# Causal mask moved from TensorE into the VectorE row-maximum pass, with exponentials computed in place in SBUF; constants, buffers and the cost model trimmed to match

A Trainium2 kernel in raw Bass, reviewed for correctness before it was run.

## The reference

~~~python
import numpy as np
import jax
import jax.numpy as jnp
def _softmax(x, axis=-1):
    return jax.nn.softmax(x, axis=axis)
def _gelu(x):
    return jax.nn.gelu(x, approximate=True)
def _silu(x):
    return jax.nn.silu(x)
def _sigmoid(x):
    return jax.nn.sigmoid(x)
def _layernorm(x, axis=-1, eps=1e-05):
    m = jnp.mean(x, axis=axis, keepdims=True)
    v = jnp.var(x, axis=axis, keepdims=True)
    return (x - m) / jnp.sqrt(v + eps)
def _scatter_add(tgt, idx, src, axis=0):
    return tgt.at[idx].add(src)
def _segment_sum(src, seg, n):
    return jax.ops.segment_sum(src, seg, n)
kernel_name = 'mk_seq_postln_d1_jaxref_r4_8d1ddb'
def setup_inputs(seed: int=0):
    np.random.seed(seed)
    _w = jnp.asarray
    def _L0_attn_setup():
        import jax, jax.numpy as jnp
        import numpy as np
        import math
        D = 512
        H = 16
        KV = 4
        DH = D // H
        REP = H // KV
        LAMBDA_INIT = 0.8 - 0.6 * math.exp(-0.3 * 0)
        ROPE_BASE = 10000.0
        EPS = 1e-05
        def _rope(x, cos, sin):
            x1, x2 = (x[..., ::2], x[..., 1::2])
            c = cos[None, None]
            s = sin[None, None]
            o1 = x1 * c - x2 * s
            o2 = x1 * s + x2 * c
            return jnp.stack([o1, o2], axis=-1).reshape(x.shape)
        def _forward(x, Wq, Wk, Wv, Wo, lambda_q1, lambda_k1, lambda_q2, lambda_k2, gn_w, gn_b):
            B, T, _ = x.shape
            q = (x @ Wq).reshape(B, T, H, 2 * DH).transpose(0, 2, 1, 3)
            k = (x @ Wk).reshape(B, T, KV, 2 * DH).transpose(0, 2, 1, 3)
            v = (x @ Wv).reshape(B, T, KV, 2 * DH).transpose(0, 2, 1, 3)
            q1, q2 = (q[..., :DH], q[..., DH:])
            k1, k2 = (k[..., :DH], k[..., DH:])
            inv = 1.0 / ROPE_BASE ** (jnp.arange(0, DH, 2, dtype=jnp.float32) / DH)
            freqs = jnp.arange(T, dtype=jnp.float32)[:, None] * inv[None, :]
            cos, sin = (jnp.cos(freqs), jnp.sin(freqs))
            q1, q2 = (_rope(q1, cos, sin), _rope(q2, cos, sin))
            k1, k2 = (_rope(k1, cos, sin), _rope(k2, cos, sin))
            k1 = jnp.repeat(k1, REP, axis=1)
            k2 = jnp.repeat(k2, REP, axis=1)
            v = jnp.repeat(v, REP, axis=1)
            mask = jnp.triu(jnp.full((T, T), -jnp.inf, dtype=x.dtype), k=1)[None, None]
            scale = 1.0 / math.sqrt(DH)
            s1 = jnp.einsum('bhtd,bhsd->bhts', q1, k1) * scale + mask
            s2 = jnp.einsum('bhtd,bhsd->bhts', q2, k2) * scale + mask
            a1 = jax.nn.softmax(s1, axis=-1)
            a2 = jax.nn.softmax(s2, axis=-1)
            lam = jnp.exp(jnp.sum(lambda_q1 * lambda_k1)) - jnp.exp(jnp.sum(lambda_q2 * lambda_k2)) + LAMBDA_INIT
            diff = a1 - lam * a2
            out = jnp.einsum('bhts,bhsd->bhtd', diff, v)
            out = out.transpose(0, 2, 1, 3)
            mean = jnp.mean(out, axis=(1, 3), keepdims=True)
            var = jnp.var(out, axis=(1, 3), keepdims=True)
            out = (out - mean) * jax.lax.rsqrt(var + EPS)
            out = out * gn_w.reshape(1, 1, H, 2 * DH) + gn_b.reshape(1, 1, H, 2 * DH)
            out = out.reshape(B, T, 2 * H * DH) * (1.0 - LAMBDA_INIT)
            return out @ Wo
        key = jax.random.key(seed)
        ks = jax.random.split(key, 12)
        B, T = (1, 512)
        s = 0.02
        return {'x': jax.random.normal(ks[0], (B, T, D), jnp.float32), 'Wq': jax.random.normal(ks[1], (D, 2 * H * DH), jnp.float32) * s, 'Wk': jax.random.normal(ks[2], (D, 2 * KV * DH), jnp.float32) * s, 'Wv': jax.random.normal(ks[3], (D, 2 * KV * DH), jnp.float32) * s, 'Wo': jax.random.normal(ks[4], (2 * H * DH, D), jnp.float32) * s, 'lambda_q1': jax.random.normal(ks[5], (DH,), jnp.float32) * 0.1, 'lambda_k1': jax.random.normal(ks[6], (DH,), jnp.float32) * 0.1, 'lambda_q2': jax.random.normal(ks[7], (DH,), jnp.float32) * 0.1, 'lambda_k2': jax.random.normal(ks[8], (DH,), jnp.float32) * 0.1, 'gn_w': jnp.ones((2 * H * DH,), jnp.float32), 'gn_b': jnp.zeros((2 * H * DH,), jnp.float32)}
    _L0_attn_in = _L0_attn_setup()
    def _L0_ffn_setup():
        import jax, jax.numpy as jnp
        import numpy as np
        D_MODEL = 512
        D_EXPERT = 2048
        EPS = 1e-08
        def ternary_quant(w):
            scale = jnp.mean(jnp.abs(w)) + EPS
            q = jnp.clip(jnp.round(w / scale), -1.0, 1.0) * scale
            return w + jax.lax.stop_gradient(q - w)
        key = jax.random.key(seed)
        k_x, k_up, k_gate, k_down = jax.random.split(key, 4)
        std_in = 1.0 / np.sqrt(D_MODEL)
        std_exp = 1.0 / np.sqrt(D_EXPERT)
        return {'x': jax.random.normal(k_x, (4, 512, D_MODEL), dtype=jnp.float32), 'W_up': jax.random.normal(k_up, (D_EXPERT, D_MODEL), dtype=jnp.float32) * std_in, 'W_gate': jax.random.normal(k_gate, (D_EXPERT, D_MODEL), dtype=jnp.float32) * std_in, 'W_down': jax.random.normal(k_down, (D_MODEL, D_EXPERT), dtype=jnp.float32) * std_exp}
    _L0_ffn_in = _L0_ffn_setup()
    _d = {'L0_attn_x': _L0_attn_in['x'], 'L0_attn_Wq': _L0_attn_in['Wq'], 'L0_attn_Wk': _L0_attn_in['Wk'], 'L0_attn_Wv': _L0_attn_in['Wv'], 'L0_attn_Wo': _L0_attn_in['Wo'], 'L0_attn_lambda_q1': _L0_attn_in['lambda_q1'], 'L0_attn_lambda_k1': _L0_attn_in['lambda_k1'], 'L0_attn_lambda_q2': _L0_attn_in['lambda_q2'], 'L0_attn_lambda_k2': _L0_attn_in['lambda_k2'], 'L0_attn_gn_w': _L0_attn_in['gn_w'], 'L0_attn_gn_b': _L0_attn_in['gn_b'], 'L0_ffn_W_up': _L0_ffn_in['W_up'], 'L0_ffn_W_gate': _L0_ffn_in['W_gate'], 'L0_ffn_W_down': _L0_ffn_in['W_down']}
    _x0 = _d['L0_attn_x']
    _d['L0_attn_x'] = jax.random.normal(jax.random.fold_in(jax.random.key(seed), 1), (4, 1024, 512), dtype=_x0.dtype)
    del _x0
    return _d
def reference(L0_attn_x, L0_attn_Wq, L0_attn_Wk, L0_attn_Wv, L0_attn_Wo, L0_attn_lambda_q1, L0_attn_lambda_k1, L0_attn_lambda_q2, L0_attn_lambda_k2, L0_attn_gn_w, L0_attn_gn_b, L0_ffn_W_up, L0_ffn_W_gate, L0_ffn_W_down):
    def _L0_attn_ref(x, Wq, Wk, Wv, Wo, lambda_q1, lambda_k1, lambda_q2, lambda_k2, gn_w, gn_b):
        import jax, jax.numpy as jnp
        import numpy as np
        import math
        D = 512
        H = 16
        KV = 4
        DH = D // H
        REP = H // KV
        LAMBDA_INIT = 0.8 - 0.6 * math.exp(-0.3 * 0)
        ROPE_BASE = 10000.0
        EPS = 1e-05
        def _rope(x, cos, sin):
            x1, x2 = (x[..., ::2], x[..., 1::2])
            c = cos[None, None]
            s = sin[None, None]
            o1 = x1 * c - x2 * s
            o2 = x1 * s + x2 * c
            return jnp.stack([o1, o2], axis=-1).reshape(x.shape)
        def _forward(x, Wq, Wk, Wv, Wo, lambda_q1, lambda_k1, lambda_q2, lambda_k2, gn_w, gn_b):
            B, T, _ = x.shape
            q = (x @ Wq).reshape(B, T, H, 2 * DH).transpose(0, 2, 1, 3)
            k = (x @ Wk).reshape(B, T, KV, 2 * DH).transpose(0, 2, 1, 3)
            v = (x @ Wv).reshape(B, T, KV, 2 * DH).transpose(0, 2, 1, 3)
            q1, q2 = (q[..., :DH], q[..., DH:])
            k1, k2 = (k[..., :DH], k[..., DH:])
            inv = 1.0 / ROPE_BASE ** (jnp.arange(0, DH, 2, dtype=jnp.float32) / DH)
            freqs = jnp.arange(T, dtype=jnp.float32)[:, None] * inv[None, :]
            cos, sin = (jnp.cos(freqs), jnp.sin(freqs))
            q1, q2 = (_rope(q1, cos, sin), _rope(q2, cos, sin))
            k1, k2 = (_rope(k1, cos, sin), _rope(k2, cos, sin))
            k1 = jnp.repeat(k1, REP, axis=1)
            k2 = jnp.repeat(k2, REP, axis=1)
            v = jnp.repeat(v, REP, axis=1)
            mask = jnp.triu(jnp.full((T, T), -jnp.inf, dtype=x.dtype), k=1)[None, None]
            scale = 1.0 / math.sqrt(DH)
            s1 = jnp.einsum('bhtd,bhsd->bhts', q1, k1) * scale + mask
            s2 = jnp.einsum('bhtd,bhsd->bhts', q2, k2) * scale + mask
            a1 = jax.nn.softmax(s1, axis=-1)
            a2 = jax.nn.softmax(s2, axis=-1)
            lam = jnp.exp(jnp.sum(lambda_q1 * lambda_k1)) - jnp.exp(jnp.sum(lambda_q2 * lambda_k2)) + LAMBDA_INIT
            diff = a1 - lam * a2
            out = jnp.einsum('bhts,bhsd->bhtd', diff, v)
            out = out.transpose(0, 2, 1, 3)
            mean = jnp.mean(out, axis=(1, 3), keepdims=True)
            var = jnp.var(out, axis=(1, 3), keepdims=True)
            out = (out - mean) * jax.lax.rsqrt(var + EPS)
            out = out * gn_w.reshape(1, 1, H, 2 * DH) + gn_b.reshape(1, 1, H, 2 * DH)
            out = out.reshape(B, T, 2 * H * DH) * (1.0 - LAMBDA_INIT)
            return out @ Wo
        return _forward(x, Wq, Wk, Wv, Wo, lambda_q1, lambda_k1, lambda_q2, lambda_k2, gn_w, gn_b)
    def _L0_ffn_ref(x, W_up, W_gate, W_down):
        import jax, jax.numpy as jnp
        import numpy as np
        D_MODEL = 512
        D_EXPERT = 2048
        EPS = 1e-08
        def ternary_quant(w):
            scale = jnp.mean(jnp.abs(w)) + EPS
            q = jnp.clip(jnp.round(w / scale), -1.0, 1.0) * scale
            return w + jax.lax.stop_gradient(q - w)
        wu = ternary_quant(W_up)
        wg = ternary_quant(W_gate)
        wd = ternary_quant(W_down)
        up = jnp.einsum('bsd,ed->bse', x, wu)
        gate = jnp.einsum('bsd,ed->bse', x, wg)
        hidden = jax.nn.silu(up) * gate
        return jnp.einsum('bse,de->bsd', hidden, wd)
    x = L0_attn_x
    x = _layernorm(x + _L0_attn_ref(x, L0_attn_Wq, L0_attn_Wk, L0_attn_Wv, L0_attn_Wo, L0_attn_lambda_q1, L0_attn_lambda_k1, L0_attn_lambda_q2, L0_attn_lambda_k2, L0_attn_gn_w, L0_attn_gn_b), axis=-1)
    x = _layernorm(x + _L0_ffn_ref(x, L0_ffn_W_up, L0_ffn_W_gate, L0_ffn_W_down), axis=-1)
    return x
_drawn_inputs = setup_inputs
def setup_inputs(seed=0):
    import zlib
    import numpy as np
    out = dict(_drawn_inputs(seed))
    spreads = {'L0_attn_gn_w': (1.0, 0.2), 'L0_attn_gn_b': (0.0, 0.1)}
    factors = {'L0_attn_lambda_q1': 6.016,
     'L0_attn_lambda_k1': 8.0,
     'L0_attn_lambda_q2': 25.311,
     'L0_attn_lambda_k2': 200.0}
    for name, (base, spread) in spreads.items():
        noise = np.random.default_rng([zlib.crc32(name.encode()), seed]).standard_normal(out[name].shape)
        drawn = base * np.exp(spread * noise) if base else spread * noise
        out[name] = jnp.asarray(drawn.astype(out[name].dtype))
    for name, factor in factors.items():
        out[name] = (out[name] * factor).astype(out[name].dtype)
    return out
~~~

## The kernel before

This version passed the check below.

Parts that the change does not touch are left out, as marked.

~~~python
import math
from collections import namedtuple
from contextlib import ExitStack
import numpy as np
import concourse.bass as bass
from concourse import mybir
F32, F32R, F16, BF16 = mybir.dt.float32, mybir.dt.float32r, mybir.dt.float16, mybir.dt.bfloat16
F8, I32 = mybir.dt.float8e4, mybir.dt.int32
ACT = mybir.ActivationFunctionType
ALU = mybir.AluOpType
AX = mybir.AxisListType
B, T, D = 4, 1024, 512
H, KV, DH = 16, 4, 32
E = 2048
P = 128
NT = T // P
DC = D // P
EB = E // P
BANK = 512
HALF_D = DH // 2
LAMBDA_INIT = 0.8 - 0.6 * math.exp(-0.3 * 0)
KEEP = 1.0 - LAMBDA_INIT
LN_EPS = 1e-5
TERNARY_EPS = 1e-8
NEG = -3.0e38
HI_BITS = -4096
XS = 1024.0
HS = 8.0
SCALE = 1.0 / math.sqrt(DH)
NH = B * H * NT
DUOS = NH // 2
CHUNKS = NH // 16
STEP = namedtuple("STEP", "b c t r duo")
T_ORDER = (7, 0, 6, 1, 5, 2, 4, 3)
# ... lines 35 to 37 left out
STEPS = [step_of(n) for n in range(NH)]
def heads_of(duo):
    n = 4 * (duo // 2) + duo % 2
    return n, n + 2
def turns(n):
    return STEPS[n].t // 4 + 1
TURN = {}
# ... lines 45 to 49 left out
SCORE_AFTER = {}
# ... lines 51 to 56 left out
JOB = namedtuple("JOB", "kind b h i j")
UNITS = ("k", "v", "q0", "q1", "q2", "q3")
ALL = ("v", "k", "q0", "q1", "q2", "q3")
PASSES = [(0, 0, ALL[:3]), (0, 1, ALL), (0, 0, ALL[3:])] + [(b, h, ALL) for b in range(1, B) for h in range(2)]
WLOADS = [(p, b, h, u) for p, (b, h, units) in enumerate(PASSES) for u in units]
PIECES = {"xT": 1, "E": 2, "O": 2, "V": 2, "wo": 4, "x1T": 1, "up": 1, "gate": 1, "y": 2}
COST = {"xT": 0.44, "E": 1.72, "O": 1.72, "V": 1.72, "wo": 1.72, "x1T": 0.44, "up": 1.73, "gate": 1.73, "y": 1.73}
# ... lines 64 to 83 left out
            out.append(JOB("x1T", b, 0, k - 3, 0))
    for ch in range(2):
        for eh in range(2):
            for eb in range(8):
                out += [JOB("up", b, ch, 8 * eh + eb, 0), JOB("gate", b, ch, 8 * eh + eb, 0)]
            out += [JOB("y", b, ch, eh, j) for j in range(4)]
    return out
def score_cost(n):
    t = STEPS[n].t
    return 0.0533 * (t + 1) + 0.1 * (1 + (t >= 4)) + 0.067
def step_cost(n):
    c = 0.0
    for k in (n, n + 1):
        if 0 <= k < NH:
            c += score_cost(k)
    if 0 <= n - LAG < NH:
        c += 0.109 * (STEPS[n - LAG].t + 1) + 0.05
    if n % 2 == 0 and 0 <= (n - 6) // 2 < DUOS:
        c += 0.22 * (STEPS[heads_of((n - 6) // 2)[0]].t + 1) + 0.35
    return c
LAG = 3
STEP_TIME = (3.2, 4.05, 4.05, 4.0)
PROJECT_BY = 390
# ... lines 107 to 196 left out
JOBS, END, AT, LEAD = lay_out()
NST = max(len(AT) + 8, LEAD + NH + 40)
AT += [[] for _ in range(NST - len(AT))]
INDEX = {job: k for k, job in enumerate(JOBS)}
ENDED = [[] for _ in range(NST + 8)]
for _k, _st in enumerate(END):
    ENDED[_st].append(_k)
ROT = {k: i for i, k in enumerate([k for k, j in enumerate(JOBS) if j.kind == "O"])}
ROT_OF = {(JOBS[k].b, JOBS[k].h, JOBS[k].j): i for k, i in ROT.items()}
XT = {k: i for i, k in enumerate([k for k, j in enumerate(JOBS) if j.kind == "xT"])}
VJ = {k: i for i, k in enumerate([k for k, j in enumerate(JOBS) if j.kind == "V"])}
X1T = {k: i for i, k in enumerate([k for k, j in enumerate(JOBS) if j.kind == "x1T"])}
HID = {k: i for i, k in enumerate([k for k, j in enumerate(JOBS) if j.kind == "gate"])}
UP = {k: i for i, k in enumerate([k for k, j in enumerate(JOBS) if j.kind == "up"])}
XT_JOB = sorted(XT)
LN = {k: i for i, k in enumerate([k for k, j in enumerate(JOBS) if j.kind == "wo" or j.kind == "y" and j.i == 1])}
LN1 = {(JOBS[k].b, JOBS[k].i): i for k, i in LN.items() if JOBS[k].kind == "wo"}
WLAST = [max(k for k, j in enumerate(JOBS) if j.kind in "EOV" and j.i == w) for w in range(len(WLOADS))]
# ... lines 215 to 217 left out
Y_LAST = [INDEX[JOB("y", b, 1, 1, 3)] for b in range(B)]
NTH = 4
PREP = 24
ABS_STEP = {4 + 2 * i: i for i in range(PREP)}
TOTAL_STEP = 54
NEG_STEP = {60 + 2 * i: i for i in range(PREP)}
TERN_STEP = {61 + 2 * i: i for i in range(PREP)}
def layer_kernel(nc, x, w_proj, wo, lams_in, gn, w_up, w_gate, w_down, rope, out):
# ... lines 226 to 229 left out
    dq = nc.dram_tensor("dq", (B, 4, 2, DH, 8, T), F32, kind="Internal").ap()
    dk = nc.dram_tensor("dk", (B, 2, DH, 8, T), F32, kind="Internal").ap()
    dv = nc.dram_tensor("dv", (B, NT, P, 256), F32, kind="Internal").ap()
    da = nc.dram_tensor("da", (B, 8, P, T), F32, kind="Internal").ap()
    ctx = ExitStack()
    with ctx:
        def sb(name, shape, dt=F32):
            return ctx.enter_context(nc.sbuf_tensor(name, shape, dt))
        def sem(name):
            return ctx.enter_context(nc.semaphore(name))
        up_t = sb("up_t", [P, DC, E], F8)
        gate_t = sb("gate_t", [P, DC, E], F8)
        down_t = sb("down_t", [P, EB, D], F8)
        ident = sb("ident", [P, P])
        ident_b = sb("ident_b", [P, P], BF16)
        mask_b = sb("mask_b", [P, P], BF16)
        blk64 = sb("blk64", [P, P])
        gn_sb = sb("gn_sb", [P, 2, 8])
        neglam = sb("neglam", [P, 1])
        mhalf = sb("mhalf", [P, 1])
        k_tanh = sb("k_tanh", [P, 1])
        k_out = sb("k_out", [P, 1])
        xs = sb("xs", [P, 2, D])
        xT = sb("xT", [P, DC, BANK])
        wr = sb("wr", [P, 2, DC, 256])
# ... lines 255 to 263 left out
        e2_long = sb("e2_long", [P, T])
        e2_short = sb("e2_short", [P, BANK])
        nmax = sb("nmax", [P, 8])
        lsum = sb("lsum", [P, 4, 2])
        linv = sb("linv", [P, 8, 2])
        coef = sb("coef", [P, 2])
        dt_long = sb("dt_long", [P, 2, NT, P])
        dt_short = sb("dt_short", [P, 3, NT // 2, P])
        r_sb = sb("r_sb", [P, P])
        wide = sb("wide", [P, 4, 2, 64])
        ra = sb("ra", [P, 2, T])
        gst = sb("gst", [P, 2, 6])
        gmv = sb("gmv", [P, 2])
        gsm = sb("gsm", [P, 8])
        at_sb = sb("at_sb", [P, 2, 8, P])
        with ExitStack() as once:
            wo_sb = once.enter_context(nc.sbuf_tensor("wo_sb", [P, 8, D], F32))
        with ExitStack() as once:
            wt = once.enter_context(nc.sbuf_tensor("wt", [P, 4, T], F32))
# ... lines 283 to 289 left out
        lrs = sb("lrs", [P, 4])
        absum = sb("absum", [P, 3, 8])
        atot = sb("atot", [P, 3])
        wscale = sb("wscale", [P, 3])
        thr = sb("thr", [P, 3, 2])
        kk = sb("kk", [P, 2])
        ones = th[:, 0, 0:P]
        lamv = th[:, 1, 0:4 * DH].rearrange("p (a b d) -> p a b d", a=2, b=2)
        lamp = th[:, 1, 4 * DH:6 * DH].rearrange("p (a d) -> p a d", a=2)
        lams = sb("lams", [P, 2])
        lame = sb("lame", [P, 2])
        S = [ctx.enter_context(nc.psum_tensor(f"S{m}", [P, 2, BANK], F32)) for m in range(2)]
        F = [ctx.enter_context(nc.psum_tensor(f"F{m}", [P, BANK], F32)) for m in range(2)]
        TB = ctx.enter_context(nc.psum_tensor("TB", [P, BANK], F32))
        PV = ctx.enter_context(nc.psum_tensor("PV", [P, BANK], F32))
        s_xin = [sem(f"s_xin{k}") for k in range(2)]
        s_win = [sem(f"s_win{k}") for k in range(2)]
        s_qin = [sem(f"s_qin{k}") for k in range(4)]
        s_kin = [sem(f"s_kin{k}") for k in range(2)]
        s_vin = [sem(f"s_vin{k}") for k in range(2)]
# ... lines 310 to 354 left out
        s_wide = sem("s_wide")
        s_rcopy = sem("s_rcopy")
        s_pvfree = sem("s_pvfree")
        s_gmv = sem("s_gmv")
        s_gm = sem("s_gm")
        s_rv = sem("s_rv")
        s_gv = sem("s_gv")
        s_gve = sem("s_gve")
        s_norm = sem("s_norm")
        N_CONST = 10
        def freed(eng, k):
            eng.wait_ge(s_ffree[k % 2], k // 2 + 1)
        def bank_of(n, m):
            t = STEPS[n].t
            w = (t + 1) * P
            if t >= 4:
                return S[m][:, :, 0:w // 2]
            return S[m][:, n // 2 % 2:n // 2 % 2 + 1, 0:w]
        def e1_of(n):
            return e1_short[:, n // 2 % 2, :] if n % 2 else e1_long[:, n // 2 % 2, :]
        def e2_of(n):
            return e2_short if n % 2 else e2_long
        def dt_of(n):
            return dt_short[:, n // 2 % 3, :, :] if n % 2 else dt_long[:, n // 2 % 2, :, :]
        def gn_step(n, lag):
            c, at = divmod(n - lag, 16)
            return c if at == 0 and 0 <= c < CHUNKS else None
        def ended(st, kinds):
            return [k for k in ENDED[st] if JOBS[k].kind in kinds] if st >= 0 else []
        block = ctx.enter_context(nc.Block())
        @block.sync
        def _(sp):
# ... lines 387 to 398 left out
            def load_q(duo):
# ... lines 400 to 402 left out
                if duo >= 4:
                    sp.wait_ge(s_score, 2 * heads_of(duo - 4)[1] + 2)
                at = 4 * (c % 2)
                src = dq[b, c // 2, :, :, at:at + 4, t * P:(t + 1) * P].rearrange("a d m t -> (a d) m t")
                for half in range(2):
                    sp.dma_start(qstk[64 * half:64 * half + 64, duo % 4, :, :], src).then_inc(s_qin[duo % 4], 16)
            def load_k(g):
                b, kv = divmod(g, KV)
                sp.wait_ge(s_hlst, 16 * (ROT_OF[b, 1, 0] + 1))
                if g >= 2:
                    sp.wait_ge(s_score, 64 * (g - 1))
                for part in range(4):
                    src = dk[b, part // 2, :, 2 * kv:2 * kv + 2, :]
                    sp.dma_start(kstk[32 * part:32 * part + 32, g % 2, :, :], src).then_inc(s_kin[g % 2], 16)
            def load_v(g):
                b, kv = divmod(g, KV)
                sp.wait_ge(s_vst, 16 * 4 * (b + 1))
                if g >= 2:
                    sp.wait_ge(s_pv, 16 * (g - 1))
                sp.dma_start(vkv[:, g % 2, :, :], dv[b, :, :, 64 * kv:64 * kv + 64].rearrange("t p d -> p t d"))\
                    .then_inc(s_vin[g % 2], 16)
# ... lines 424 to 426 left out
            def load_a(i):
                b, k = divmod(i, NT)
                if k == 0:
                    for slot in range(2):
                        sp.wait_ge(s_rast[slot], 16 * 4 * (b + 1))
                if i >= 2:
                    b2, k2 = divmod(i - 2, NT)
# ... lines 434 to 505 left out
        def _(pe):
            def turn(n, half):
                at = TURN[n, half]
                if half == 0:
                    pe.wait_ge(s_comb, n + 1)
                if at:
                    pe.wait_ge(s_tbfree, at)
                for k in range(min(4, STEPS[n].t + 1 - 4 * half)):
                    col = (4 * half + k) * P
                    last = nc.tensor.transpose(TB[:, k * P:(k + 1) * P], e1_of(n)[:, col:col + P], ident[:, :])
                last.then_inc(s_tb, 1)
            def scores(n, m):
                b, c, t, r, duo = STEPS[n]
                g = n // 32
                if r == 0 and m == 0:
                    pe.wait_ge(s_qin[duo % 4], 32 * (duo // 4 + 1))
                if n % 32 == 0 and m == 0:
                    pe.wait_ge(s_kin[g % 2], 64 * (g // 2 + 1))
                if SCORE_AFTER[2 * n + m]:
                    pe.wait_ge(s_exp, SCORE_AFTER[2 * n + m])
                slot = bank_of(n, m)
                parts, w = slot.shape[1], slot.shape[2]
                for h in range(parts):
                    nc.tensor.matmul(slot[:, h, :], qstk[:, duo % 4, 2 * r + m, :].bitcast(F32R),
                                     kstk[:, g % 2, m, h * w:(h + 1) * w].bitcast(F32R),
                                     start=True, stop=h < parts - 1)
                nc.tensor.matmul(slot[:, parts - 1, w - P:w], ident_b[:, :], mask_b[:, :], start=False, stop=True)\
                    .then_inc(s_score, 1)
            def values(duo):
                first, second = heads_of(duo)
                t = STEPS[first].t
                g = duo // 16
                if duo % 16 == 0:
                    pe.wait_ge(s_vin[g % 2], 16 * (g // 2 + 1))
                pe.wait_ge(s_tbfree, TURN[second, turns(second) - 1] + 1)
                if duo:
                    pe.wait_ge(s_pvfree, duo)
                for kb in range(t + 1):
                    for r, n in enumerate((first, second)):
                        nc.tensor.matmul(PV[64 * r:64 * r + 64, 0:P], vkv[:, g % 2, kb, :], dt_of(n)[:, kb, :],
                                         start=kb == 0, stop=kb == t)
                pe.wait_ge(s_wide, duo + 1)
                nc.tensor.transpose(PV[:, P:2 * P], wide[:, duo % 4, :, :].rearrange("p r d -> p (r d)"), ident[:, :])\
                    .then_inc(s_pv, 1)
            def fill(k, piece):
                job = JOBS[k]
                bank = F[k % 2]
                last_piece = piece == PIECES[job.kind] - 1
                if piece == 0 and k >= 2:
                    freed(pe, k - 2)
                if job.kind == "xT":
                    i = XT[k]
                    pe.wait_ge(s_xin[i % 2], 16 * (i // 2 + 1))
                    for c in range(DC):
                        last = nc.tensor.transpose(bank[:, c * P:(c + 1) * P], xs[:, i % 2, c * P:(c + 1) * P], ident[:, :])
                elif job.kind in ("E", "O"):
                    if piece == 0:
                        freed(pe, x_turned(job.i, 3))
                        pe.wait_ge(s_win[job.i % 2], 16 * (job.i // 2 + 1))
                    at = 0 if job.kind == "E" else P
                    for c in range(2 * piece, 2 * piece + 2):
                        last = nc.tensor.matmul(bank[:, :], wr[:, job.i % 2, c, at:at + P], xT[:, c, :],
                                                start=c == 0, stop=c == DC - 1)
                elif job.kind == "V":
                    if piece == 0:
                        freed(pe, x_turned(job.i, 2 * job.j + 1))
                        pe.wait_ge(s_win[job.i % 2], 16 * (job.i // 2 + 1))
                    at = (2 * job.j + piece) * P
                    for c in range(DC):
                        last = nc.tensor.matmul(bank[:, piece * 256:(piece + 1) * 256], xT[:, c, at:at + P],
                                                wr[:, job.i % 2, c, :], start=c == 0, stop=c == DC - 1)
                elif job.kind == "wo":
                    i = 8 * job.b + job.i
                    if piece == 0:
                        if job.i == 0:
                            pe.wait_ge(s_wo, 16 * 8 * (job.b + 1))
                        pe.wait_ge(s_ain[i % 2], 16 * (i // 2 + 1))
                    for c in range(2 * piece, 2 * piece + 2):
                        last = nc.tensor.matmul(bank[:, :], at_sb[:, i % 2, c, :], wo_sb[:, c, :], start=c == 0, stop=c == 7)
                elif job.kind == "x1T":
                    pe.wait_ge(s_ln, LN1[job.b, job.i] + 1)
                    for c in range(DC):
                        last = nc.tensor.transpose(bank[:, c * P:(c + 1) * P], x1[:, job.i, c * P:(c + 1) * P], ident[:, :])
                elif job.kind in ("up", "gate"):
                    if job.kind == "up" and job.i == 0:
                        freed(pe, INDEX[JOB("x1T", job.b, 0, 4 * job.h + 3, 0)])
                        if job.b == 0 and job.h == 0:
                            pe.wait_ge(s_tern, PREP)
                    w = up_t if job.kind == "up" else gate_t
                    for c in range(DC):
# ... lines 596 to 599 left out
                else:
                    f = HID[INDEX[JOB("gate", job.b, job.h, 8 * job.i, 0)]]
                    for e in range(4 * piece, 4 * piece + 4):
                        if job.j == 0:
                            pe.wait_ge(s_hlo, f + e + 1)
                        for part in range(2):
                            last = nc.tensor.matmul(bank[:, :], hid[:, part, e, job.j * P:(job.j + 1) * P],
                                                    down_t[:, 8 * job.i + e, :], start=e == 0 and part == 0,
                                                    stop=e == 7 and part == 1)
                if last_piece:
                    last.then_inc(s_ffull, 1)
            pe.wait_ge(s_const, N_CONST)
            for st in range(NST):
                n = st - LEAD
# ... lines 614 to 627 left out
                if chunk is not None:
                    pe.wait_ge(s_gmv, chunk + 1)
                    nc.tensor.matmul(PV[:, 256:257], blk64[:, :], gmv[:, 0:1], start=True, stop=True).then_inc(s_gm, 1)
                chunk = gn_step(n, 26)
                if chunk is not None:
                    pe.wait_ge(s_rv, chunk + 1)
                    nc.tensor.matmul(PV[:, 257:258], blk64[:, :], gsm[:, 2:3], start=True, stop=True).then_inc(s_gv, 1)
                if n == TOTAL_STEP:
                    pe.wait_ge(s_atot, 1)
                    nc.tensor.matmul(PV[:, 260:263], ones, atot[:, :], start=True, stop=True).then_inc(s_tot, 1)
                if n % 2 == 0 and 0 <= (n - 6) // 2 < DUOS:
                    values((n - 6) // 2)
# ... lines 640 to 642 left out
                    scores(n + 1, 0)
        @block.scalar
        def _(act):
            def evict(n, half):
                blocks = min(4, STEPS[n].t + 1 - 4 * half)
                act.wait_ge(s_tb, TURN[n, half] + 1)
                nc.scalar.activation(dt_of(n)[:, 4 * half:4 * half + blocks, :].rearrange("p k q -> p (k q)"),
                                     TB[:, 0:blocks * P], ACT.Copy).then_inc(s_tbfree, 1)
            def exponent(n, m):
                slot = bank_of(n, m)
                parts, w = slot.shape[1], slot.shape[2]
                e = (e1_of(n), e2_of(n))[m][:, 0:parts * w]
                u = 2 * n + m
                act.wait_ge(s_negmax, u + 1)
                nc.scalar.activation(e.rearrange("p (h w) -> p h w", h=parts), slot, ACT.Exp, bias=nmax[:, u % 8:u % 8 + 1],
                                     scale=1.0, accum_out=lsum[:, n % 4, m:m + 1]).then_inc(s_exp, 1)
            def load_x(i):
                p, j = divmod(i, 4)
                b, h, _ = PASSES[p]
                if i >= 2:
                    act.wait_ge(s_ffull, XT_JOB[i - 2] + 1)
                act.dma_start(xs[:, i % 2, :], x_tiles[8 * b + 4 * h + j]).then_inc(s_xin[i % 2], 16)
            def load_w(i):
                if i >= 2:
                    act.wait_ge(s_ffull, WLAST[i - 2] + 1)
                act.dma_start(wr[:, i % 2, :, :], w_proj[UNITS.index(WLOADS[i][3])]).then_inc(s_win[i % 2], 16)
            def empty(k):
# ... lines 670 to 685 left out
                else:
# ... lines 687 to 689 left out
                    if f >= NTH:
                        act.wait_ge(s_hlo, f - NTH + 1)
                    nc.scalar.activation(th[:, f % NTH, :], bank[:, :], ACT.Tanh, scale=k_tanh[:, :]).then_inc(s_th, 1)
            def hidden_high(k):
                f = HID[k]
                freed(act, k)
                nc.scalar.activation(hid[:, 0, JOBS[k].i % 8, :], th[:, f % NTH, :], ACT.Copy).then_inc(s_hhi, 1)
            load_x(0)
            load_w(0)
            load_x(1)
            act.dma_start(lamv[:, :, :, :], lams_in.rearrange("(o a) b d -> o a b d", o=1)
                          .broadcast_to((P, 2, 2, DH))).then_inc(s_lamin, 16)
            act.dma_start(gn_sb[:, :, :], gn).then_inc(s_gn, 16)
            act.dma_start(cs[:, :, :], rope).then_inc(s_cs, 16)
            load_w(1)
            act.wait_ge(s_lam, 1)
            nc.scalar.activation(lame[:, :], lams[:, :], ACT.Exp).then_inc(s_lamexp, 1)
            for st in range(NST):
                n = st - LEAD
                duo = (n - 7) // 2
                if n % 2 and 0 <= duo < DUOS:
                    act.wait_ge(s_pv, duo + 1)
                    if duo:
                        act.wait_ge(s_pvfree, duo)
                    nc.scalar.activation(r_sb[:, :], PV[:, P:2 * P], ACT.Copy).then_inc(s_rcopy, 1)
                for k in ended(st - 1, ("xT", "V", "x1T", "up")):
                    empty(k)
# ... lines 717 to 739 left out
        def _(pool):
            done = [0]
            def link(ins):
                done[0] += 1
                ins.then_inc(s_plink, 1)
                pool.wait_ge(s_plink, done[0])
            made = [0]
            def const(ins):
                made[0] += 1
                ins.then_inc(s_const, 1)
                pool.wait_ge(s_const, made[0])
            for m in (ident, ident_b, mask_b, blk64):
                const(nc.gpsimd.memset(m[:, :], 0.0))
            const(nc.gpsimd.memset(ones, 1.0))
            const(nc.gpsimd.memset(blk64[0:64, 0:64], 1.0 / 64))
            const(nc.gpsimd.memset(blk64[64:128, 64:128], 1.0 / 64))
            for m in (ident, ident_b):
                const(nc.gpsimd.affine_select(out=m[:, :], in_=m[:, :], compare_op=ALU.not_equal, fill=1.0, base=0,
                                              pattern=[[-1, P]], channel_multiplier=1))
            const(nc.gpsimd.affine_select(out=mask_b[:, :], in_=mask_b[:, :], compare_op=ALU.is_ge, fill=NEG, base=0,
                                          pattern=[[-1, P]], channel_multiplier=1))
            assert made[0] == N_CONST
            link(nc.gpsimd.memset(mhalf[:, :], -0.5))
            pool.wait_ge(s_gn, 16)
            link(nc.gpsimd.tensor_scalar(gn_sb[:, :, :], gn_sb[:, :, :], KEEP, None, ALU.mult))
            for st in range(NST):
                n = st - LEAD
                if 0 <= n - 1 < NH:
                    if n == 1:
                        pool.wait_ge(s_neglam, 1)
                    k = n - 1
                    pool.wait_ge(s_linv, n)
                    nc.gpsimd.tensor_scalar(coef[:, k % 2:k % 2 + 1], lsum[:, k % 4, 0:1], linv[:, k % 8, 1:2],
                                            neglam[:, :], ALU.mult, ALU.mult).then_inc(s_coef, 1)
                    if STEPS[k].r:
                        duo = STEPS[k].duo
                        if duo >= 4:
                            pool.wait_ge(s_pv, duo - 3)
                        nc.gpsimd.tensor_copy(wide[:, duo % 4, :, :], linv[:, (k - 2) % 8:k % 8 + 1:2, 0:1]
                                              .broadcast_to((P, 2, 64))).then_inc(s_wide, 1)
                for k in ended(st - 2, ("gate",)):
                    f = HID[k]
                    eb = JOBS[k].i % 8
                    pool.wait_ge(s_hhi, f + 1)
                    nc.gpsimd.tensor_tensor(hid[:, 1, eb, :], th[:, f % NTH, :], hid[:, 0, eb, :], ALU.subtract)\
                        .then_inc(s_hlo, 1)
                for k in ended(st - 1, ("wo", "y")):
                    if k in LN:
                        i = LN[k]
                        pool.wait_ge(s_var, i + 1)
                        veps = lmv[:, i % 4, 1:2]
                        link(nc.gpsimd.tensor_scalar(veps, veps, LN_EPS, None, ALU.add))
                        nc.gpsimd.tensor_tensor(lrs[:, i % 4:i % 4 + 1], veps, mhalf[:, :], ALU.pow).then_inc(s_rstd, 1)
                for k in ended(st - 1, ("O",)):
                    freed(pool, k)
                    nc.gpsimd.tensor_tensor(t4[:, 0, :], t4[:, 0, :], t4[:, 2, :], ALU.subtract)
                    nc.gpsimd.tensor_tensor(t4[:, 1, :], t4[:, 1, :], t4[:, 3, :], ALU.add).then_inc(s_rot, 1)
                for k in ended(st - 2, ("O",)):
                    pool.wait_ge(s_hi, ROT[k] + 1)
                    nc.gpsimd.tensor_tensor(hl[:, 2:4, :], t4[:, 0:2, :], hl[:, 0:2, :], ALU.subtract).then_inc(s_lo, 1)
                chunk = gn_step(n, 28)
                if chunk is not None:
                    c = chunk % 8
                    pool.wait_ge(s_gve, chunk + 1)
                    link(nc.gpsimd.tensor_tensor(gsm[:, 4:5], gsm[:, 3:4], mhalf[:, :], ALU.pow))
                    link(nc.gpsimd.tensor_tensor(gsm[:, 5:6], gsm[:, 4:5], gn_sb[:, 0, c:c + 1], ALU.mult))
                    link(nc.gpsimd.tensor_tensor(gsm[:, 6:7], gsm[:, 0:1], gsm[:, 5:6], ALU.mult))
                    link(nc.gpsimd.tensor_tensor(gsm[:, 7:8], gn_sb[:, 1, c:c + 1], gsm[:, 6:7], ALU.subtract))
                    nc.gpsimd.tensor_scalar(ra[:, chunk % 2, :], ra[:, chunk % 2, :], gsm[:, 5:6], gsm[:, 7:8],
                                            ALU.mult, ALU.add).then_inc(s_norm, 1)
                if n >= 0 and n in NEG_STEP:
                    i = NEG_STEP[n]
                    if i == 0:
                        pool.wait_ge(s_thr, 1)
                    pool.wait_ge(s_wt[i % 4], 16 * (PREP // 4 + i // 4 + 1))
                    if i >= 2:
                        pool.wait_ge(s_tern, i - 1)
                    nc.gpsimd.tensor_scalar(x1_lo[:, i % 2, :], wt[:, i % 4, :], thr[:, i // 8, 1:2], None, ALU.is_lt)\
                        .then_inc(s_neg, 1)
        @block.vector
        def _(dve):
            chain = [0]
            def link(ins):
                chain[0] += 1
                ins.then_inc(s_link, 1)
                dve.wait_ge(s_link, chain[0])
            def neg_max(n, m):
                u = 2 * n + m
                dve.wait_ge(s_score, u + 1)
                nc.vector.tensor_reduce(nmax[:, u % 8:u % 8 + 1], bank_of(n, m), AX.XY, ALU.max, negate=True)\
                    .then_inc(s_negmax, 1)
            def variance(k):
                i = LN[k]
                job = JOBS[k]
                t = job.i if job.kind == "wo" else 4 * job.h + job.j
                freed(dve, k)
                link(nc.vector.bn_stats(lst[:, i % 4, :], x1[:, t, :]))
                nc.vector.bn_aggr(lmv[:, i % 4, :], lst[:, i % 4, :]).then_inc(s_var, 1)
            def normalise(k):
                i = LN[k]
                job = JOBS[k]
                t = job.i if job.kind == "wo" else 4 * job.h + job.j
                dve.wait_ge(s_rstd, i + 1)
                nc.vector.tensor_scalar(x1[:, t, :], x1[:, t, :], lmv[:, i % 4, 0:1], lrs[:, i % 4:i % 4 + 1],
                                        ALU.subtract, ALU.mult).then_inc(s_ln, 1)
            def empty(k):
# ... lines 846 to 848 left out
                if job.kind in ("E", "O"):
# ... lines 850 to 852 left out
                    if u == 0:
                        dve.wait_ge(s_cs, 16)
                    elif job.kind == "E":
                        dve.wait_ge(s_lo, u)
                    dve.wait_ge(s_ffull, k + 1)
                    at, first, second = (0, cos, sin) if job.kind == "E" else (2, sin, cos)
                    nc.vector.scalar_tensor_tensor(t4[:, at, :], bank[:, :], s, first, ALU.mult, ALU.mult)
                    nc.vector.scalar_tensor_tensor(t4[:, at + 1, :], bank[:, :], s, second, ALU.mult, ALU.mult).then_inc(free, 1)
                elif job.kind == "wo":
                    dve.wait_ge(s_ffull, k + 1)
                    dve.wait_ge(s_xr[job.i // 2], 16 * (job.b + 1))
                    nc.vector.tensor_tensor(x1[:, job.i, :], bank[:, :], x1[:, job.i, :], ALU.add).then_inc(free, 1)
                    variance(k)
                elif job.kind == "x1T":
                    dve.wait_ge(s_xhi, X1T[k] + 1)
                    cols = slice(job.i * P, (job.i + 1) * P)
                    nc.vector.scalar_tensor_tensor(x1_lo[:, :, cols], bank[:, :].rearrange("p (c q) -> p c q", c=DC), XS,
                                                   x1_hi[:, :, cols], ALU.mult, ALU.subtract).then_inc(free, 1)
                elif job.kind == "up":
                    f = UP[k]
                    dve.wait_ge(s_th, f + 1)
                    nc.vector.scalar_tensor_tensor(th[:, f % NTH, :], th[:, f % NTH, :], 1.0, bank[:, :], ALU.add, ALU.mult)\
                        .then_inc(free, 1)
                elif job.kind == "gate":
                    f = HID[k]
                    freed(dve, INDEX[JOB("up", job.b, job.h, job.i, 0)])
                    dve.wait_ge(s_ffull, k + 1)
                    nc.vector.scalar_tensor_tensor(th[:, f % NTH, :], th[:, f % NTH, :], 0.5 / (XS * XS * HS), bank[:, :],
                                                   ALU.mult, ALU.mult).then_inc(free, 1)
                else:
                    t = 4 * job.h + job.j
                    dve.wait_ge(s_ffull, k + 1)
                    nc.vector.scalar_tensor_tensor(x1[:, t, :], bank[:, :], k_out[:, :], x1[:, t, :], ALU.mult, ALU.add)\
                        .then_inc(free, 1)
                    if job.i == 1:
                        variance(k)
            dve.wait_ge(s_lamin, 16)
            link(nc.vector.tensor_tensor(lamp[:, :, :], lamv[:, :, 0, :], lamv[:, :, 1, :], ALU.mult))
            nc.vector.tensor_reduce(lams[:, :], lamp[:, :, :], AX.X, ALU.add).then_inc(s_lam, 1)
            dve.wait_ge(s_lamexp, 1)
            nc.vector.scalar_tensor_tensor(neglam[:, :], lame[:, 1:2], -LAMBDA_INIT, lame[:, 0:1],
                                           ALU.add, ALU.subtract).then_inc(s_neglam, 1)
            for st in range(NST):
                n = st - LEAD
                duo = (n - 7) // 2
                if 0 <= n < NH:
                    neg_max(n, 0)
                if 0 <= n - 1 < NH:
                    k = n - 1
                    dve.wait_ge(s_exp, 2 * n)
                    nc.vector.reciprocal(linv[:, k % 8, :], lsum[:, k % 4, :]).then_inc(s_linv, 1)
                for k in ended(st - 1, ("E", "O", "wo", "x1T", "up", "gate", "y")):
                    empty(k)
                if n % 2 and 0 <= duo < DUOS:
                    dve.wait_ge(s_rcopy, duo + 1)
                chunk = gn_step(n, 25)
                if chunk is not None:
                    dve.wait_ge(s_gm, chunk + 1)
                    nc.vector.tensor_copy(gsm[:, 0:1], PV[:, 256:257])
                    link(nc.vector.tensor_tensor(gsm[:, 1:2], gmv[:, 0:1], PV[:, 256:257], ALU.subtract))
                    link(nc.vector.tensor_tensor(gsm[:, 1:2], gsm[:, 1:2], gsm[:, 1:2], ALU.mult))
                    nc.vector.tensor_tensor(gsm[:, 2:3], gsm[:, 1:2], gmv[:, 1:2], ALU.add).then_inc(s_rv, 1)
                chunk = gn_step(n, 27)
                if chunk is not None:
                    dve.wait_ge(s_gv, chunk + 1)
                    nc.vector.tensor_scalar(gsm[:, 3:4], PV[:, 257:258], LN_EPS, None, ALU.add).then_inc(s_gve, 1)
                if n == TOTAL_STEP + 1:
                    dve.wait_ge(s_tot, 1)
                    link(nc.vector.tensor_scalar(wscale[:, :], PV[:, 260:263], 1.0 / (E * D), TERNARY_EPS, ALU.mult, ALU.add))
                if n % 2 and 0 <= duo < DUOS:
                    t = STEPS[heads_of(duo)[0]].t
                    chunk = duo // 8
                    if duo % 8 == 0 and chunk >= 2:
                        dve.wait_ge(s_rast[chunk % 2], 16 * (chunk // 2))
                    nc.vector.tensor_tensor(ra[:, chunk % 2, t * P:(t + 1) * P], PV[:, 0:P], r_sb[:, :], ALU.mult)\
                        .then_inc(s_pvfree, 1)
                if 0 <= n < NH:
                    neg_max(n, 1)
                if 0 <= n - 1 < NH:
                    k = n - 1
                    w = (STEPS[k].t + 1) * P
                    dve.wait_ge(s_coef, n)
                    nc.vector.scalar_tensor_tensor(e1_of(k)[:, 0:w], e2_of(k)[:, 0:w], coef[:, k % 2:k % 2 + 1],
                                                   e1_of(k)[:, 0:w], ALU.mult, ALU.add).then_inc(s_comb, 1)
                for k in ended(st - 2, ("wo", "y")):
                    if k in LN:
                        normalise(k)
                for k in ended(st - 2, ("O",)):
                    u = ROT[k]
                    dve.wait_ge(s_rot, u + 1)
                    if u:
                        dve.wait_ge(s_hlst, 16 * u)
                    nc.vector.tensor_scalar(hl[:, 0:2, :].bitcast(I32), t4[:, 0:2, :].bitcast(I32), HI_BITS, None,
                                            ALU.bitwise_and).then_inc(s_hi, 1)
                chunk = gn_step(n, 22)
                if chunk is not None:
                    dve.wait_ge(s_pvfree, 8 * chunk + 8)
                    nc.vector.bn_stats(gst[:, 0, :], ra[:, chunk % 2, 0:BANK])
                    link(nc.vector.bn_stats(gst[:, 1, :], ra[:, chunk % 2, BANK:T]))
                    nc.vector.bn_aggr(gmv[:, :], gst[:, :, :].rearrange("p h s -> p (h s)")).then_inc(s_gmv, 1)
                if n == TOTAL_STEP - 1:
                    dve.wait_ge(s_abs, PREP)
                    nc.vector.tensor_reduce(atot[:, :], absum[:, :, :], AX.X, ALU.add).then_inc(s_atot, 1)
                if n == TOTAL_STEP + 2:
                    nc.vector.tensor_scalar(thr[:, :, 0], wscale[:, :], 0.5, None, ALU.mult)
# ... lines 958 to 980 left out
def kernel(**inputs):
# ... lines 982 to 993 left out
    args = [nc.dram_tensor(n, a.shape, mybir.dt.from_np(a.dtype), kind="ExternalInput").ap() for n, a in arrays.items()]
    args.append(nc.dram_tensor("out", (B, T, D), F32, kind="ExternalOutput").ap())
# ... lines 996 to 999 left out
~~~

## The change

The score matmuls no longer finish with an extra bf16 identity-times-mask matmul. Instead one VectorE `tensor_tensor_reduce` reads the score bank, adds a full-width mask whose last 128 columns hold the triangle, writes the negated sum to the `e1`/`e2` buffers and yields the negated row maximum. ScalarE then computes the exponential in place in SBUF with `scale=-1.0`, so a score bank is released as soon as VectorE has read it, and TensorE waits on `s_negmax` instead of `s_exp`. The wider mask is paid for by dropping `ident_b`, cutting `wide` to three slots and placing `lams` and `lame` in unused columns of `th`; `score_cost` drops the removed matmul.

~~~diff
--- before.py
+++ after.py
@@ -89,9 +89,9 @@
             out += [JOB("y", b, ch, eh, j) for j in range(4)]
     return out
 def score_cost(n):
     t = STEPS[n].t
-    return 0.0533 * (t + 1) + 0.1 * (1 + (t >= 4)) + 0.067
+    return 0.0533 * (t + 1) + 0.1 * (1 + (t >= 4))
 def step_cost(n):
     c = 0.0
     for k in (n, n + 1):
         if 0 <= k < NH:
@@ -240,10 +240,9 @@
         up_t = sb("up_t", [P, DC, E], F8)
         gate_t = sb("gate_t", [P, DC, E], F8)
         down_t = sb("down_t", [P, EB, D], F8)
         ident = sb("ident", [P, P])
-        ident_b = sb("ident_b", [P, P], BF16)
-        mask_b = sb("mask_b", [P, P], BF16)
+        mask_b = sb("mask_b", [P, T], BF16)
         blk64 = sb("blk64", [P, P])
         gn_sb = sb("gn_sb", [P, 2, 8])
         neglam = sb("neglam", [P, 1])
         mhalf = sb("mhalf", [P, 1])
@@ -269,9 +268,9 @@
         coef = sb("coef", [P, 2])
         dt_long = sb("dt_long", [P, 2, NT, P])
         dt_short = sb("dt_short", [P, 3, NT // 2, P])
         r_sb = sb("r_sb", [P, P])
-        wide = sb("wide", [P, 4, 2, 64])
+        wide = sb("wide", [P, 3, 2, 64])
         ra = sb("ra", [P, 2, T])
         gst = sb("gst", [P, 2, 6])
         gmv = sb("gmv", [P, 2])
         gsm = sb("gsm", [P, 8])
@@ -295,10 +294,10 @@
         kk = sb("kk", [P, 2])
         ones = th[:, 0, 0:P]
         lamv = th[:, 1, 0:4 * DH].rearrange("p (a b d) -> p a b d", a=2, b=2)
         lamp = th[:, 1, 4 * DH:6 * DH].rearrange("p (a d) -> p a d", a=2)
-        lams = sb("lams", [P, 2])
-        lame = sb("lame", [P, 2])
+        lams = th[:, 1, 6 * DH:6 * DH + 2]
+        lame = th[:, 1, 6 * DH + 2:6 * DH + 4]
         S = [ctx.enter_context(nc.psum_tensor(f"S{m}", [P, 2, BANK], F32)) for m in range(2)]
         F = [ctx.enter_context(nc.psum_tensor(f"F{m}", [P, BANK], F32)) for m in range(2)]
         TB = ctx.enter_context(nc.psum_tensor("TB", [P, BANK], F32))
         PV = ctx.enter_context(nc.psum_tensor("PV", [P, BANK], F32))
@@ -360,9 +359,9 @@
         s_rv = sem("s_rv")
         s_gv = sem("s_gv")
         s_gve = sem("s_gve")
         s_norm = sem("s_norm")
-        N_CONST = 10
+        N_CONST = 8
         def freed(eng, k):
             eng.wait_ge(s_ffree[k % 2], k // 2 + 1)
         def bank_of(n, m):
             t = STEPS[n].t
@@ -373,8 +372,10 @@
         def e1_of(n):
             return e1_short[:, n // 2 % 2, :] if n % 2 else e1_long[:, n // 2 % 2, :]
         def e2_of(n):
             return e2_short if n % 2 else e2_long
+        def e_of(n, m):
+            return (e1_of(n), e2_of(n))[m]
         def dt_of(n):
             return dt_short[:, n // 2 % 3, :, :] if n % 2 else dt_long[:, n // 2 % 2, :, :]
         def gn_step(n, lag):
             c, at = divmod(n - lag, 16)
@@ -521,17 +522,15 @@
                     pe.wait_ge(s_qin[duo % 4], 32 * (duo // 4 + 1))
                 if n % 32 == 0 and m == 0:
                     pe.wait_ge(s_kin[g % 2], 64 * (g // 2 + 1))
                 if SCORE_AFTER[2 * n + m]:
-                    pe.wait_ge(s_exp, SCORE_AFTER[2 * n + m])
+                    pe.wait_ge(s_negmax, SCORE_AFTER[2 * n + m])
                 slot = bank_of(n, m)
                 parts, w = slot.shape[1], slot.shape[2]
                 for h in range(parts):
-                    nc.tensor.matmul(slot[:, h, :], qstk[:, duo % 4, 2 * r + m, :].bitcast(F32R),
-                                     kstk[:, g % 2, m, h * w:(h + 1) * w].bitcast(F32R),
-                                     start=True, stop=h < parts - 1)
-                nc.tensor.matmul(slot[:, parts - 1, w - P:w], ident_b[:, :], mask_b[:, :], start=False, stop=True)\
-                    .then_inc(s_score, 1)
+                    last = nc.tensor.matmul(slot[:, h, :], qstk[:, duo % 4, 2 * r + m, :].bitcast(F32R),
+                                            kstk[:, g % 2, m, h * w:(h + 1) * w].bitcast(F32R), start=True, stop=True)
+                last.then_inc(s_score, 1)
             def values(duo):
                 first, second = heads_of(duo)
                 t = STEPS[first].t
                 g = duo // 16
@@ -544,9 +543,9 @@
                     for r, n in enumerate((first, second)):
                         nc.tensor.matmul(PV[64 * r:64 * r + 64, 0:P], vkv[:, g % 2, kb, :], dt_of(n)[:, kb, :],
                                          start=kb == 0, stop=kb == t)
                 pe.wait_ge(s_wide, duo + 1)
-                nc.tensor.transpose(PV[:, P:2 * P], wide[:, duo % 4, :, :].rearrange("p r d -> p (r d)"), ident[:, :])\
+                nc.tensor.transpose(PV[:, P:2 * P], wide[:, duo % 3, :, :].rearrange("p r d -> p (r d)"), ident[:, :])\
                     .then_inc(s_pv, 1)
             def fill(k, piece):
                 job = JOBS[k]
                 bank = F[k % 2]
@@ -648,15 +647,13 @@
                 act.wait_ge(s_tb, TURN[n, half] + 1)
                 nc.scalar.activation(dt_of(n)[:, 4 * half:4 * half + blocks, :].rearrange("p k q -> p (k q)"),
                                      TB[:, 0:blocks * P], ACT.Copy).then_inc(s_tbfree, 1)
             def exponent(n, m):
-                slot = bank_of(n, m)
-                parts, w = slot.shape[1], slot.shape[2]
-                e = (e1_of(n), e2_of(n))[m][:, 0:parts * w]
+                e = e_of(n, m)[:, 0:(STEPS[n].t + 1) * P]
                 u = 2 * n + m
                 act.wait_ge(s_negmax, u + 1)
-                nc.scalar.activation(e.rearrange("p (h w) -> p h w", h=parts), slot, ACT.Exp, bias=nmax[:, u % 8:u % 8 + 1],
-                                     scale=1.0, accum_out=lsum[:, n % 4, m:m + 1]).then_inc(s_exp, 1)
+                nc.scalar.activation(e, e, ACT.Exp, bias=nmax[:, u % 8:u % 8 + 1], scale=-1.0,
+                                     accum_out=lsum[:, n % 4, m:m + 1]).then_inc(s_exp, 1)
             def load_x(i):
                 p, j = divmod(i, 4)
                 b, h, _ = PASSES[p]
                 if i >= 2:
@@ -702,9 +699,9 @@
             act.dma_start(gn_sb[:, :, :], gn).then_inc(s_gn, 16)
             act.dma_start(cs[:, :, :], rope).then_inc(s_cs, 16)
             load_w(1)
             act.wait_ge(s_lam, 1)
-            nc.scalar.activation(lame[:, :], lams[:, :], ACT.Exp).then_inc(s_lamexp, 1)
+            nc.scalar.activation(lame, lams, ACT.Exp).then_inc(s_lamexp, 1)
             for st in range(NST):
                 n = st - LEAD
                 duo = (n - 7) // 2
                 if n % 2 and 0 <= duo < DUOS:
@@ -747,18 +744,17 @@
             def const(ins):
                 made[0] += 1
                 ins.then_inc(s_const, 1)
                 pool.wait_ge(s_const, made[0])
-            for m in (ident, ident_b, mask_b, blk64):
+            for m in (ident, mask_b, blk64):
                 const(nc.gpsimd.memset(m[:, :], 0.0))
             const(nc.gpsimd.memset(ones, 1.0))
             const(nc.gpsimd.memset(blk64[0:64, 0:64], 1.0 / 64))
             const(nc.gpsimd.memset(blk64[64:128, 64:128], 1.0 / 64))
-            for m in (ident, ident_b):
-                const(nc.gpsimd.affine_select(out=m[:, :], in_=m[:, :], compare_op=ALU.not_equal, fill=1.0, base=0,
-                                              pattern=[[-1, P]], channel_multiplier=1))
-            const(nc.gpsimd.affine_select(out=mask_b[:, :], in_=mask_b[:, :], compare_op=ALU.is_ge, fill=NEG, base=0,
+            const(nc.gpsimd.affine_select(out=ident[:, :], in_=ident[:, :], compare_op=ALU.not_equal, fill=1.0, base=0,
                                           pattern=[[-1, P]], channel_multiplier=1))
+            const(nc.gpsimd.affine_select(out=mask_b[:, T - P:T], in_=mask_b[:, T - P:T], compare_op=ALU.is_ge, fill=NEG,
+                                          base=0, pattern=[[-1, P]], channel_multiplier=1))
             assert made[0] == N_CONST
             link(nc.gpsimd.memset(mhalf[:, :], -0.5))
             pool.wait_ge(s_gn, 16)
             link(nc.gpsimd.tensor_scalar(gn_sb[:, :, :], gn_sb[:, :, :], KEEP, None, ALU.mult))
@@ -772,11 +768,11 @@
                     nc.gpsimd.tensor_scalar(coef[:, k % 2:k % 2 + 1], lsum[:, k % 4, 0:1], linv[:, k % 8, 1:2],
                                             neglam[:, :], ALU.mult, ALU.mult).then_inc(s_coef, 1)
                     if STEPS[k].r:
                         duo = STEPS[k].duo
-                        if duo >= 4:
-                            pool.wait_ge(s_pv, duo - 3)
-                        nc.gpsimd.tensor_copy(wide[:, duo % 4, :, :], linv[:, (k - 2) % 8:k % 8 + 1:2, 0:1]
+                        if duo >= 3:
+                            pool.wait_ge(s_pv, duo - 2)
+                        nc.gpsimd.tensor_copy(wide[:, duo % 3, :, :], linv[:, (k - 2) % 8:k % 8 + 1:2, 0:1]
                                               .broadcast_to((P, 2, 64))).then_inc(s_wide, 1)
                 for k in ended(st - 2, ("gate",)):
                     f = HID[k]
                     eb = JOBS[k].i % 8
@@ -824,11 +820,19 @@
                 ins.then_inc(s_link, 1)
                 dve.wait_ge(s_link, chain[0])
             def neg_max(n, m):
                 u = 2 * n + m
+                slot = bank_of(n, m)
+                parts, w = slot.shape[1], slot.shape[2]
+                out, mask = (a.rearrange("p (h w) -> p h w", h=parts)
+                             for a in (e_of(n, m)[:, 0:parts * w], mask_b[:, T - parts * w:T]))
+                if u == 0:
+                    dve.wait_ge(s_const, N_CONST)
+                if m == 0 and n >= 4:
+                    dve.wait_ge(s_tb, TURN[n - 4, turns(n - 4) - 1] + 1)
                 dve.wait_ge(s_score, u + 1)
-                nc.vector.tensor_reduce(nmax[:, u % 8:u % 8 + 1], bank_of(n, m), AX.XY, ALU.max, negate=True)\
-                    .then_inc(s_negmax, 1)
+                nc.vector.tensor_tensor_reduce(out, slot, mask, -1.0, -NEG, ALU.add, ALU.min,
+                                               nmax[:, u % 8:u % 8 + 1]).then_inc(s_negmax, 1)
             def variance(k):
                 i = LN[k]
                 job = JOBS[k]
                 t = job.i if job.kind == "wo" else 4 * job.h + job.j
@@ -887,9 +891,9 @@
                     if job.i == 1:
                         variance(k)
             dve.wait_ge(s_lamin, 16)
             link(nc.vector.tensor_tensor(lamp[:, :, :], lamv[:, :, 0, :], lamv[:, :, 1, :], ALU.mult))
-            nc.vector.tensor_reduce(lams[:, :], lamp[:, :, :], AX.X, ALU.add).then_inc(s_lam, 1)
+            nc.vector.tensor_reduce(lams, lamp[:, :, :], AX.X, ALU.add).then_inc(s_lam, 1)
             dve.wait_ge(s_lamexp, 1)
             nc.vector.scalar_tensor_tensor(neglam[:, :], lame[:, 1:2], -LAMBDA_INIT, lame[:, 0:1],
                                            ALU.add, ALU.subtract).then_inc(s_neglam, 1)
             for st in range(NST):
~~~

## The check

The check is the build for the chip, then a run in the instruction-level simulator with its race detector on. The run must end, and the outputs must be finite and agree with the reference within bounds. The ways it can end:

A. it passes
B. a data race: two accesses to the same memory (SBUF, PSUM or DRAM) that nothing orders, a PSUM bank conflict among them
C. a semaphore race: a wait that different increments can meet, or an increment or clear that is not ordered with a wait and can change what the wait sees
D. deadlock or hang: instructions wait on each other for ever, whether the build finds the cycle, the simulator stops, or the run times out
E. NaN or inf turns up in an output or on the way
F. wrong values: finite, but they differ from the reference by more than the check allows
G. a read of memory that was never written or still holds another tile's data, or an access out of bounds
H. the build refuses the kernel: no space, an operand or instruction that the hardware rules do not allow, or a check of the builder such as low-precision accumulation
I. the chip stops the program with an error

## The review, before the run

**Arithmetic.** The call passes scale -1.0, initial value `-NEG`, `ALU.add` and `ALU.min`. Read as (in0 + in1) times scale, it writes -(s + mask) and accumulates -max. ScalarE then forms exp(-e + nmax) = exp(s + mask - max), as before. A masked entry is about 3e38 and finite, and its exponential is 0. Every row keeps its diagonal entry, so the initial 3e38 never survives. If scale applied to in0 alone, the sign of the mask would be wrong, but the code is consistent with the first reading.

**Mask alignment.** For t = 4, `parts` = 2 and `w` = 320, so the mask is `mask_b[:, 384:1024]` and the triangle covers the last 128 columns of part 1. The old matmul masked the same place. For t < 4 there is one part of (t+1)·128 columns, which fits `e1_short` and `e2_short`.

**Score banks.** Old and new waits use the same count. `s_exp` and `s_negmax` each rise once per u, in u order. ScalarE no longer touches S, so VectorE's read is the last one and `pe.wait_ge(s_negmax, SCORE_AFTER[2 * n + m])` is sufficient. Each matmul is its own `start=True, stop=True` group in its own bank. Only one tensor input of the VectorE instruction is in PSUM, which is the most that the Trainium skill's PSUM page allows.

**e1 reuse.** VectorE now writes `e1_of(n)` before ScalarE does. The slot's previous head is n-4, and its last reader is a PE transpose. `dve.wait_ge(s_tb, TURN[n - 4, turns(n - 4) - 1] + 1)` covers that reader. With `LAG` = 3 that turn belongs to PE step n-1. It depends on combine(n-4), which VectorE issued at step n-3, so no cycle appears.

**e2 reuse.** `e2_of(n)` was last read by combine(n-2), which VectorE issues at the end of step n-1. `neg_max(n, 1)` comes later on the same queue. ScalarE's earlier write is covered by `dve.wait_ge(s_exp, 2 * n)` one step before. This write-after-read rests only on VectorE program order and is the least explicit ordering in the change. An earlier read followed by a later write on one in-order engine should be accepted. The old code already relied on in-order VectorE completion when ScalarE wrote e2 after `s_negmax`.

**nmax and lsum.** At step n, all exponentials below u = 2n-2 are already awaited, so the `u % 8` ring is safe. Writes to `lsum[n % 4]` still follow combine(n-2), which awaited the Pool coefficient.

**wide.** With three slots, `s_pv >= duo - 2` means values(duo-3) has finished. For duo = 2j+3, Pool writes at step 4j+8 and values(2j) runs at PE step 4j+6. There is slack, and `coef` is issued before the wait in the Pool step. Writer and reader both use `% 3`.

**Constants.** 3 + 1 + 2 memsets and 2 selects make 8, matching `N_CONST`. VectorE waits on `s_const` at u = 0, before it first reads the mask.

**lams and lame.** They take columns 192–195 of `th[:, 1]`, past `lamv` (0–127) and `lamp` (128–191). `s_lam` and `s_lamexp` order the exchange, and the tanh tiles come much later.

**Space.** The mask grows by 1792 bytes per partition. `ident_b` returns 256, `wide` 512, and the two small tensors a few more, so the net is about 1 KiB. Adding the visible tensors to likely sizes for the omitted ones lands a few hundred bytes under the 208 KiB the skill's SBUF page gives as usable. This is tight, and the omitted lines prevent an exact sum. Moving even two 8-byte tensors suggests the layout was fitted to the limit.

**Schedule.** A lower `score_cost` makes `lay_out` repack jobs. Visible users of F, `t4`, `hl`, `th` and `wr` wait on semaphores, so a moved job should not race. A deadlock could come from the packer placing three F jobs too close together, which the omitted lines must prevent.

**Least trusted:** the e2 reuse ordered by queue alone, then SBUF space.

A 74, B 8, C 1, D 5, E 1, F 3, G 1, H 6, I 1.

Forecast: A

## The result

The version failed with a data race.

~~~text
RaceCondition: Single-core race (core 0)
WRITE(e2_short) without proper synchronization with prior op READ(e2_short) which is DVE instruction #51, but this WRITE is only synchronized with DVE instructions through #50.
Prior Instruction I-24723 : DVE TensorScalarPtr wait:S[s_coef]>=2 out=[dt.float32@e1_short_set:[[1024, 128], [1, 128]]] in=[dt.float32@e2_short_set:[[512, 128], [1, 128]], dt.float32@coef_set+1:[[2, 128], [1, 1]], dt.float32@e1_short_set:[[1024, 128], [1, 128]]] op0=AluOpType.mult reverse0=False op1=AluOpType.add reverse1=False apply_transpose=False is_tensor_scalar_addr=False is_scalar_tensor_tensor=True is_tensor_tensor_scan=False negate_second_output=False  update:S[s_comb]++1
Current Instruction I-24732 : DVE TENSOR_TENSOR_REDUCE_ADD_MIN wait:S[s_score]>=8 out=[dt.float32@e2_short_set:[[512, 128], [1, 128]], dt.float32@nmax_set+7:[[8, 128], [1, 1]]] in=[dt.float32@S1_set+512:[[1024, 128], [1, 128]], dt.bfloat16@mask_b_set+896:[[1024, 128], [1, 128]], 300000000000000000000000000000000000000, -1] isa_opcode=174 verify=True op_name=TENSOR_TENSOR_REDUCE_ADD_MIN rd1_en=True subdim=0 shape=CustomDveShape.TTSS imm2=0.0 row=1 perf_max=0 stateful=False 
~~~

## The repair

A later version passed the same check. Against the failing version:

~~~diff
--- before.py
+++ after.py
@@ -823,18 +823,20 @@
                 u = 2 * n + m
                 slot = bank_of(n, m)
                 parts, w = slot.shape[1], slot.shape[2]
                 out, mask = (a.rearrange("p (h w) -> p h w", h=parts)
                              for a in (e_of(n, m)[:, 0:parts * w], mask_b[:, T - parts * w:T]))
                 if u == 0:
                     dve.wait_ge(s_const, N_CONST)
                 if m == 0 and n >= 4:
                     dve.wait_ge(s_tb, TURN[n - 4, turns(n - 4) - 1] + 1)
+                if m == 1 and n >= 2:
+                    dve.wait_ge(s_comb, n - 1)
                 dve.wait_ge(s_score, u + 1)
                 nc.vector.tensor_tensor_reduce(out, slot, mask, -1.0, -NEG, ALU.add, ALU.min,
                                                nmax[:, u % 8:u % 8 + 1]).then_inc(s_negmax, 1)
             def variance(k):
                 i = LN[k]
                 job = JOBS[k]
                 t = job.i if job.kind == "wo" else 4 * job.h + job.j
                 freed(dve, k)
                 link(nc.vector.bn_stats(lst[:, i % 4, :], x1[:, t, :]))
~~~

## Why

**What changed for e2.** Before the change, `e2_of(n)` was written by ScalarE. After it, the row-maximum pass on VectorE writes `out` into `e_of(n, m)`, which for m = 1 is `e2_short` or `e2_long`. Each has one slot, reused every second head. Its last reader is the combine two heads earlier, also on VectorE, which reads `e2_of(k)[:, 0:w]`.

**The two instructions in the message.** The prior one waits for `S[s_coef]>=2`. The code has `dve.wait_ge(s_coef, n)`, so n = 2 and k = 1: it is combine(1), at the end of step 2. The current one waits for `S[s_score]>=8`. That is u + 1 = 8, so u = 7: it is `neg_max(3, 1)` in step 3, and it writes `nmax_set+7`. Both heads are odd, so both use `e2_short`. Both are 128 columns wide.

**Order on the VectorE queue.** Step 2 ends with `neg_max(2, 1)` and then combine(1). Step 3 runs `neg_max(3, 0)`, the reciprocal for head 2 and then `neg_max(3, 1)`. Job work may fall between these.

**What `neg_max(3, 1)` has waited for.** The `s_tb` wait stands under `m == 0 and n >= 4`, so it does not apply. The reciprocal waited for `s_exp` ≥ 6, which is exponent(2, 1), and that exponent waited for `neg_max(2, 1)`. This chain reaches VectorE up to `neg_max(2, 1)` and no further.

The printed code puts `neg_max(2, 1)` immediately before combine(1). That fits "only synchronized with DVE instructions through #50" when the read is #51. The `s_score` wait may bring a second chain through `s_negmax`, but the report shows that it reaches no further either. So the write follows the read in program order, and no semaphore orders them.

**Why the old version passed.** There ScalarE wrote e2 after waiting for `s_negmax` at u + 1. That increment was attached to the old `neg_max(3, 1)`, which stands after combine(1) in the queue. The checker accepted that increment as covering the read. The change made `neg_max` itself the writer, so its own increment comes too late.

**The repair.** Two lines do it: `if m == 1 and n >= 2:` and `dve.wait_ge(s_comb, n - 1)`. `s_comb` rises once per combine, in head order, so n - 1 means that combine(n-2) has finished. For n = 3 the value is 2, which is combine(1). The condition covers both e2 buffers.

The holder, combine(n-2), stands before the waiter in the same queue, so the self-wait adds no cycle. It is a real completion wait, so it cures the missing order. The diff contains no other lines. For m = 0 nothing was needed: the `s_tb` wait reaches combine(n-4) through the transposes, which wait for `s_comb`.

**Not settled.** By the printed code, `neg_max(2, 1)` reuses `e2_long` after combine(0) in the same way, one step earlier. The tool did not report that pair first. A wait in the job work between them may have covered it; the evidence does not say.

## On a chip

No run shown demonstrates harm on a chip; only the checker is shown to object. The Trainium skill's page "VectorE: DVE Perf Modes" measures stale data for a same-engine read-after-write without a semaphore, and reports that one intervening VectorE op removes it. Here the hazard is a write after a read with at least two VectorE instructions between in the code, so wrong data looks unlikely but is not excluded.

## The review in hindsight

The review found the exact place, called it least trusted and still chose A, leaving B at 8. The step that failed is "An earlier read followed by a later write on one in-order engine should be accepted." That was assumed, not derived.

The support given for it does not carry over. In the old code the writer was ScalarE, and it waited for an increment on a VectorE instruction queued after the combine. In the new code the writer is that instruction, and in the reported pair none of its waits reaches the combine.

Counting the printed waits would have pointed to this, though the lines that fill `SCORE_AFTER` are left out. The review cited `dve.wait_ge(s_exp, 2 * n)` for ScalarE's earlier write. For n = 3 that wait reaches back to `neg_max(2, 1)`, one instruction short of combine(1). The VectorE block's own `link` helper, which waits for its own increment, also signals that queue order is not taken as sufficient here for a read after a write, which is what its printed uses guard; it does not by itself settle a write after a read.

The later version, with only this wait added, passed, so the SBUF space and packer worries did not come true.

## What to carry to other kernels

When a buffer's writer moves from one engine to another, work out its reuse ordering again. A cross-engine wait that covered an earlier read may vanish when the writer becomes the very instruction that used to send the signal. Here the race detector did not accept program order on VectorE as ordering for a write after a read. For each reuse, count the last increment the writer has waited for and check whether it belongs to the last reader. If it belongs to a later instruction instead, check that this instruction's completion implies the reader's: the increment of a later DMA or of a sequencer-only instruction does not show a compute reader complete unless its engine has waited for that reader or drained.
